# A change to a kernel

A Trainium2 kernel in raw Bass. Each change is traced through the code before it is run; then its result is given, and at the end why.

## The inputs

From the reference program:

~~~python
kernel_name = 'mk_decoder_preln_d1_seqx_r8_217c9c'
~~~

The reference program's inputs, by name, type and shape:

~~~text
x: float32 [64, 128, 128]
ctx_1024: float32 [64, 77, 128]
mask_BxSxS2_if1: int32 [64, 128, 77]
L0_attn_Wq: float32 [128, 128]
L0_attn_Wk: float32 [128, 128]
L0_attn_Wv: float32 [128, 128]
L0_attn_Wff: float32 [128, 128]
L0_attn_bff: float32 [128]
L0_xattn_Wq: float32 [128, 128]
L0_xattn_bq: float32 [128]
L0_xattn_Wk: float32 [128, 128]
L0_xattn_bk: float32 [128]
L0_xattn_Wv: float32 [128, 128]
L0_xattn_bv: float32 [128]
L0_xattn_Wo: float32 [128, 128]
L0_xattn_bo: float32 [128]
L0_ffn_Wp: float32 [128, 128]
L0_ffn_sim_matrix: float32 [8, 128]
L0_ffn_temperature: float32 []
L0_ffn_W1: float32 [8, 128, 512]
L0_ffn_b1: float32 [8, 512]
L0_ffn_W2: float32 [8, 512, 128]
L0_ffn_b2: float32 [8, 128]
~~~

## The kernel

This version passes the check below. Parts that the changes do not touch are left out, as marked.

~~~python
import concourse.bass as bass
from concourse import mybir
from contextlib import ExitStack
F32 = mybir.dt.float32
F32R = mybir.dt.float32r
BF16 = mybir.dt.bfloat16
I32 = mybir.dt.int32
U32 = mybir.dt.uint32
ALU = mybir.AluOpType
ACT = mybir.ActivationFunctionType
AX = mybir.AxisListType
B, S, D = 64, 128, 128
SC = 77
H, DH = 16, 8
E, F = 8, 512
NS = 4
NB = B // NS
T = NS * S
# ... lines 19 to 26 left out
MASKED = -(2.0 ** 100)
LN_EPS = 1e-5
TS = 512
TQ = TS // 128
DW = D + 2
# ... lines 32 to 37 stand in the diff
UNITS = 4 * NS
LEAD = 1
STEPS = UNITS + LEAD + 2
BANK = {"q": 0, "k": 0, "cq": 1, "ck": 1, "m": 0, "cm": 0}
VW = 32
class Steps:
    def __init__(self, sem, per, base=0):
        self.sem, self.per, self.base = sem, per, base
    def val(self, block, k=None):
        return block * self.per + (self.base + (self.per if k is None else k))
def program(nc, x, ctx_in, mask, Wq, Wk, Wv, Wff, bff, xWq, xbq, xWk, xbk, xWv, xbv, xWo, xbo,
            Wp, WpT, sim, temp, W1, b1, W2, b2, out):
    ctx = ExitStack()
    with ctx:
        def sb(name, shape, dt=F32):
            return ctx.enter_context(nc.sbuf_tensor(name, shape, dt))
        def pb(name, shape):
            return ctx.enter_context(nc.psum_tensor(name, shape, F32))
        def sem(name, per=1):
            return Steps(ctx.enter_context(nc.semaphore(name)), per)
        def dram(name, shape, dt=F32):
            return nc.dram_tensor(name, shape, dt, kind="Internal").ap()
# ... lines 60 to 66 stand in the diff
        xs_d = dram("xs_d", [SLOTS, DW])
        ident = sb("ident", [128, 128])
        identb = sb("identb", [128, 128], BF16)
        mhalf = sb("mhalf", [128, NS])
        iota8 = sb("iota8", [128, E])
        w_q, w_k, w_v, w_ff = (sb(n, [128, 128]) for n in ("w_q", "w_k", "w_v", "w_ff"))
        cw_q, cw_k, cw_v, cw_o = (sb(n, [128, 128]) for n in ("cw_q", "cw_k", "cw_v", "cw_o"))
        bff_b, bo_b = sb("bff_b", [128, D]), sb("bo_b", [128, D])
        bv_b = sb("bv_b", [SC, D])
        bq_c, bk_c = sb("bq_c", [128, 1]), sb("bk_c", [128, 1])
        wp_n = sb("wp_n", [128, 128])
        wpx = sb("wpx", [128, D + E])
        sim_n, sim_u, sim_j = sb("sim_n", [E, D]), sb("sim_u", [E, D]), sb("sim_j", [E, D])
        sim_sq_sum, sim_ss, sim_rn = sb("sim_sq_sum", [E, 1]), sb("sim_ss", [E, 1]), sb("sim_rn", [E, 1])
        simT = sb("simT", [128, E])
        temp_b, itemp = sb("temp_b", [128, 1]), sb("itemp", [128, 1])
        tri, ones = sb("tri", [128, 128], BF16), sb("ones", [128, 128], BF16)
        base = sb("base", [128, E])
        big = sb("big", [128, 4, NS * H * VW])
        vaug, cvaug = ([big[:, g + i].rearrange("p (s h w) -> p s h w", s=NS, h=H) for i in range(2)] for g in (0, 2))
        wf = big[:].rearrange("p a (e j f) -> p (a e) j f", e=E // 4, j=2)
        tab = sb("tab", [128, 2, NT], I32)
        phase_a = ctx.enter_context(ExitStack())
        def sa(name, shape, dt=F32):
            return phase_a.enter_context(nc.sbuf_tensor(name, shape, dt))
        def pair(name, shape, dt=F32):
            return [sa(f"{name}{i}", shape, dt) for i in range(2)]
        xin, xagain = sa("xin", [128, NS, D]), sa("xagain", [128, NS, D])
        cin = sa("cin", [SC, NS, D])
        mk = sa("mk", [128, NS, SC], I32)
        mbias = pair("mbias", [128, NS, SC], BF16)
        xres, x2, x3 = (sa(n, [128, NS, D]) for n in ("xres", "x2", "x3"))
        x2res = pair("x2res", [128, NS, D])
        xn = {n: sa(f"xn_{n}", [128, NS, D]) for n in ("1", "2", "3")}
        xnT = {n: sa(f"xnT_{n}", [128, T]) for n in ("1", "2", "3")}
# ... lines 102 to 107 left out
        parts = {n: sa(f"parts_{n}", [128, 3, T], BF16) for n in ("q", "k", "cq")}
        parts["ck"] = sa("parts_ck", [128, 3, TC], BF16)
        parts["m"] = parts["cm"] = sa("parts_m", [H, 3, T], BF16)
        rest = {n: sa(f"rest_{n}", [128, T]) for n in ("q", "k", "cq")}
        rest["ck"] = sa("rest_ck", [128, TC])
        rest["m"] = rest["cm"] = sa("rest_m", [H, T])
        qs, cqs = pair("qs", [KM, HG, T], BF16), pair("cqs", [KM, HG, T], BF16)
        ks, cks = pair("ks", [KM, H, T], BF16), pair("cks", [KM, H, TC], BF16)
        negm = {n: sa(f"negm_{n}", [128, NS, 2, HG]) for n in ("m", "cm")}
        probs = [sa(f"probs{i}", [128, T]) for i in range(3)]
        oT = dict.fromkeys("sc", sa("oT", [128, NS, T]))
        rden = {n: sa(f"rden_{n}", [128, NS, H]) for n in ("s", "c")}
        on = dict.fromkeys("sc", sa("on", [128, NS, H, DH]))
        onT = dict.fromkeys("sc", sa("onT", [128, T]))
        sq_junk = sa("sq_junk", [128, NS, D])
# ... lines 123 to 127 left out
        dv, ev, den = (sa(n, [128, NS]) for n in ("dv", "ev", "den"))
        eq1, eq2, pos = (sa(n, [128, NS, E]) for n in ("eq1", "eq2", "pos"))
        here = [sa(f"here{k}", [128, NS, E]) for k in range(2)]
        chosen = sa("chosen", [128, NS, E], BF16)
# ... lines 132 to 138 stand in the diff
        sc_a = [pb(f"sc_a{i}", [128, 512]) for i in range(2)]
        pv = [pb(f"pv{i}", [128, 512]) for i in range(2)]
        wb = [pb(f"wb{i}", [128, 512]) for i in range(2)]
        const_in = sem("const_in")
        ident_ok = sem("ident_ok")
        preset = {n: sem(f"preset_{n}") for n in ("k", "ck", "v", "cv")}
        ones_in = sem("ones_in", 32)
        gate_set, gate_mm, gate_ev = sem("gate_set"), sem("gate_mm"), sem("gate_ev")
        xa_in = sem("xa_in", 16)
        x_in, c_in, mk_in = sem("x_in", 16), sem("c_in", 16), sem("mk_in", 16)
# ... lines 149 to 154 left out
        ONE = ("x1T", "x2T", "x3T", "cT", "q", "k", "v", "cq", "ck", "cv", "m", "cm", "onT_s", "onT_c",
# ... lines 156 to 161 left out
        part1 = {n: sem(f"{n}_part1") for n in ("q", "k", "cq", "ck", "m", "cm")}
        part2 = {n: sem(f"{n}_part2") for n in part1}
        part3 = {n: sem(f"{n}_part3") for n in part1}
        dumped = {n: sem(f"{n}_dumped", 48) for n in ("q", "k", "cq", "ck")}
        dumped["m"], dumped["cm"] = sem("m_dumped", 16), sem("cm_dumped", 16)
        stacked = {n: sem(f"{n}_stacked", 16 if n in ("q", "cq") else 32) for n in part1}
        max_f = {n: sem(f"{n}_sc_filled", UNITS) for n in ("m", "cm")}
        max_ok = {n: sem(f"{n}_max_ok", UNITS) for n in ("m", "cm")}
        st_f = {n: sem(f"st_{n}_filled", UNITS) for n in ("s", "c")}
        exp_ok = {n: sem(f"exp_{n}_ok", UNITS) for n in ("s", "c")}
        pv_ok = {n: sem(f"pv_{n}_ok", UNITS) for n in ("s", "c")}
        oT_ok = {n: sem(f"oT_{n}_ok", NS) for n in ("s", "c")}
        rden_ok = {n: sem(f"rden_{n}_ok", NS) for n in ("s", "c")}
        ss_ok = sem("ss_ok", 2)
# ... lines 176 to 182 stand in the diff
        CONSTS = [(w_q, Wq), (w_k, Wk), (w_v, Wv), (w_ff, Wff), (cw_q, xWq), (cw_k, xWk), (cw_v, xWv), (cw_o, xWo),
                  (bff_b, bff.unsqueeze(0).broadcast_to([128, D])), (bo_b, xbo.unsqueeze(0).broadcast_to([128, D])),
                  (bv_b, xbv.unsqueeze(0).broadcast_to([SC, D])),
                  (bq_c, xbq.unsqueeze(1)), (bk_c, xbk.unsqueeze(1)), (wp_n, Wp), (wpx[:, 0:D], WpT), (sim_n, sim),
                  (temp_b, temp.unsqueeze(0).broadcast_to([128, 1]))]
        empty = oT["c"][:].rearrange("p s q -> p (s q)")[:, 0:TQ * DW].rearrange("p (c w) -> p c w", c=TQ)
        scrap = xn["1"][:].rearrange("p s d -> p (s d)")
        widths = dict(cnt=E, tls=E, ends=E, rest_rows=E, base_i=E, past=NT, skip=NT, tab_f=2 * NT, more=E * (B * S // TS))
        at = {n: sum(list(widths.values())[:k]) for k, n in enumerate(widths)}
        cnt, tls, ends, rest_rows, base_i, past, skip, tab_f, more = (scrap[:, at[n]:at[n] + w] for n, w in widths.items())
        base_i, tab_f = base_i.bitcast(I32), tab_f.rearrange("p (k i) -> p k i", k=2)
        more = more.rearrange("p (e k) -> p e k", e=E)
        def on_(b):
            return not isinstance(b, int) or 0 <= b < NB
        def steps(engine, body, after={}):
            for t in range(-3, 4):
                body(t, t % 2)
                if t in after:
                    after[t]()
            with engine.Fori(4, NB - 4, 2) as t:
                body(t, 0)
                body(again(engine, t, 1), 1)
            for t in range(NB - 4, NB + 4):
                body(t, t % 2)
                if t in after:
                    after[t]()
        def again(engine, t, ahead=0):
            if isinstance(t, int):
                return t + ahead
            copy = engine.alloc_register()
            engine.reg_add(copy, t, ahead)
            return engine.snap(copy, min_val=t.min_val + ahead, max_val=t.max_val + ahead)
        def wait_block(engine, s, b, k=None):
            if on_(b):
                engine.wait_ge(s.sem, s.val(b, k))
        with nc.Block() as block:
            @block.sync
            def _(sp):
# ... lines 221 to 223 left out
                def dump(n, b):
# ... lines 225 to 227 left out
                    if n in ("q", "cq"):
                        runs = [(0, 3, p[:, 0:1, :].broadcast_to([128, 3, cols])),
                                (3, 5, p[:, 1:2, :].broadcast_to([128, 2, cols])), (5, 6, p[:, 2:3, :])]
# ... lines 231 to 234 left out
                def stack(n, b, dst):
                    sp.wait_ge(dumped[n].sem, dumped[n].val(b))
                    if n in ("k", "ck") and isinstance(b, int) and b < 2:
                        sp.wait_ge(preset[n].sem, b + 1)
                        cols = dst.shape[2] // NS
                        for g in range(NG):
                            sp.dma_start(dst[KR + 3 * g:KR + 3 * (g + 1), g * HG:(g + 1) * HG, :]
                                         .rearrange("c j (s k) -> c (j s) k", k=cols),
                                         ones[0:3, 0:cols].unsqueeze(1).broadcast_to([3, HG * NS, cols])).then_inc(ones_in.sem, 16)
                    if n in ("q", "cq"):
                        view = stk[n].rearrange("c (i g j) t -> (c i g) j t", i=DH, g=NG)
                        sp.dma_start(dst[0:KR, :, :], view).then_inc(stacked[n].sem, 16)
                    else:
                        view = stk[n].rearrange("c (i g j) t -> g (c i) j t", i=DH, g=NG)
                        for g in range(NG):
                            sp.dma_start(dst[g:KR:NG, g * HG:(g + 1) * HG, :], view[g]).then_inc(stacked[n].sem, 16)
                def fold(n, b, dst):
# ... lines 252 to 255 left out
                    for g in range(NG):
                        sp.dma_start(dst[KR + 3 * g:KR + 3 * g + 3, :, :], view[g]).then_inc(stacked[n].sem, 16)
                def body(t, par):
                    if on_(t):
                        wait_block(sp, filled["cT"], t - 1)
                        sp.dma_start(cin[:], ctx_v[t]).then_inc(c_in.sem, 16)
                        wait_block(sp, mb_ok, t - 1)
                        sp.dma_start(mk[:], mask_v[t]).then_inc(mk_in.sem, 16)
                        wait_block(sp, xres_ok, t - 1)
                        sp.dma_start(xagain[:], x_v[t]).then_inc(xa_in.sem, 16)
                    if on_(t - 1):
                        for n, dst in (("cq", cqs), ("ck", cks)):
                            wait_block(sp, st_f["c"], t - 3)
                            stack(n, t - 1, dst[1 - par])
                    if on_(t - 2):
# ... lines 271 to 277 stand in the diff
                    if on_(t):
                        wait_block(sp, stacked["ck"], t - 1)
                        sp.nop(nofuse=True)
                        dump("ck", t)
                    if on_(t + 3):
                        wait_block(sp, ln_ok["1"], t + 2)
                        sp.dma_start(xin[:], x_v[t + 3]).then_inc(x_in.sem, 16)
# ... lines 285 to 290 left out
                    if on_(t):
                        dump("cq", t)
                steps(sp, body, {-3: constants})
                sp.wait_ge(pv_ok["s"].sem, pv_ok["s"].val(NB - 1))
                sp.wait_ge(pv_ok["c"].sem, pv_ok["c"].val(NB - 1))
                sp.dma_start(wf[:, :, 0, :], W1.rearrange("e d f -> d e f")).then_inc(w_in.sem, 16)
                for e in range(E):
                    sp.dma_start(wf[:, e, 1, :].rearrange("p (c d) -> p c d", c=FC), W2[e].rearrange("(c f) d -> f c d", f=128))\
# ... lines 299 to 301 left out
                for e in range(E):
                    end = sp.value_load(base_i[0:1, e:e + 1], min_val=0, max_val=E * REGION - TS)
                    sp.dma_start(xs_d[bass.ds(end, TS)].rearrange("(p c) w -> p c w", c=TQ), empty).then_inc(fill_st.sem, 16)
# ... lines 305 to 307 left out
                sp.wait_ge(x3_st.sem, x3_st.val(NB - 1))
            @block.gpsimd
            def _(pool):
                fill = xrow[:, :, 0, :]
                nc.gpsimd.memset(ident[:], 0.0).then_inc(ident_ok.sem, 1)
# ... lines 313 to 317 left out
                for m in (ident, identb):
                    nc.gpsimd.affine_select(out=m[:], in_=m[:], compare_op=ALU.not_equal, fill=1.0, base=0,
                                            pattern=[[-1, 128]], channel_multiplier=1).then_inc(ident_ok.sem, 1)
                nc.gpsimd.affine_select(out=tri[:], in_=ones[:], compare_op=ALU.is_gt, fill=0.0, base=0,
# ... lines 322 to 330 stand in the diff
                    pool.wait_ge(ln_ve[n].sem, ln_ve[n].val(b))
                    nc.gpsimd.tensor_tensor(out=lnrs[n][:], in0=lnve[n][:], in1=mhalf[:], op=ALU.pow)\
                        .then_inc(ln_rs[n].sem, 1)
                def residual(dst, src, bias, done):
                    nc.gpsimd.tensor_tensor(out=dst[:], in0=src[:], in1=bias[:].unsqueeze(1).broadcast_to([128, NS, D]),
                                            op=ALU.add).then_inc(done.sem, 1)
# ... lines 337 to 340 left out
                def enlist(b):
# ... lines 342 to 344 left out
                    for c in range(2 * NS):
                        nc.gpsimd.indirect_dma_start(out=xs_d, in_=xrow[:, c // 2, c % 2, :], in_offset=None,
                                                     out_offset=bass.IndirectOffsetOnAxis(ap=slot_i[:, c:c + 1], axis=0))\
                            .then_inc(listed.sem, 16)
                def body(t, par):
                    if on_(t):
                        wait_block(pool, drained["y_s"], t - 1)
                        pool.wait_ge(xa_in.sem, xa_in.val(t))
                        residual(xres, xagain, bff_b, xres_ok)
                    if on_(t - 2):
                        third("cm", t - 2)
                    if on_(t - 1):
                        wait_block(pool, drained["y_c"], t - 3)
                        pool.wait_ge(drained["y_s"].sem, drained["y_s"].val(t - 1))
                        residual(x2res[1 - par], x2, bo_b, x2res_ok)
# ... lines 360 to 365 left out
                    if on_(t):
                        third("ck", t)
# ... lines 368 to 378 left out
                    if on_(t):
                        third("cq", t)
                        wait_block(pool, st_f["c"], t - 2)
                        pool.wait_ge(mk_in.sem, mk_in.val(t))
# ... lines 383 to 389 left out
                def numbers():
# ... lines 391 to 394 left out
                    nc.gpsimd.iota(iota_r[:], pattern=[[REGION, E]], base=0, channel_multiplier=0,
                                   allow_small_or_imprecise_dtypes=True).then_inc(iotas.sem, 1)
                    nc.gpsimd.iota(iota_k[:], pattern=[[TS, S * B // TS]], base=0, channel_multiplier=0,
                                   allow_small_or_imprecise_dtypes=True).then_inc(iotas.sem, 1)
                    nc.gpsimd.iota(iota_t[:], pattern=[[1, NT]], base=0, channel_multiplier=0,
                                   allow_small_or_imprecise_dtypes=True).then_inc(iotas.sem, 1)
                    zeros(cks, "ck")
                def spare_tiles():
# ... lines 403 to 415 stand in the diff
            @block.scalar
            def _(act):
                for dst, src in CONSTS[1::2]:
                    act.dma_start(dst[:], src).then_inc(const_in.sem, 16)
                act.wait_ge(const_in.sem, 16 * len(CONSTS))
                def evac(dst, n, b, bank, cols=T, rows=128):
# ... lines 422 to 457 left out
                def body(t, par):
                    def in_x(u):
# ... lines 460 to 463 left out
                        if u == 6 and on_(t - 2):
                            first("cm", t - 2)
                        if u == 8 and on_(t - 2):
                            second("cm", t - 2)
# ... lines 468 to 473 left out
                        if u == 11 and on_(t):
                            wait_block(act, dumped["ck"], t - 1)
                            first("ck", t, bk_c)
# ... lines 477 to 480 left out
                        if u == 13 and on_(t):
                            second("ck", t)
                    def in_y(u):
                        if 0 <= u < 0 + NS and on_(t - 3):
                            if u == 0:
                                wait_block(act, rows_ok, t - 4)
                            normalise("3", t - 3, x3, u - 0)
# ... lines 488 to 501 left out
                        if u in (10, 11) and on_(t - 3):
# ... lines 503 to 505 left out
                            for k in range(2):
                                s, a = 2 * half + k, (D + E) * k
                                i = nc.scalar.activation(sq_junk[:, s, :], wb[half][:, a:a + D], ACT.Square,
# ... lines 509 to 527 left out
                def gate():
# ... lines 529 to 531 left out
                    nc.scalar.activation(wpx[:, D:D + E], wb[0][:, 0:E], ACT.Copy).then_inc(gate_ev.sem, 1)
                steps(act, body, {-1: gate})
            @block.vector
            def _(dve):
# ... lines 536 to 546 left out
                def stats(n, b, src):
# ... lines 548 to 556 left out
                    nc.vector.tensor_scalar(lnve[n][:], lnmv[n][:, :, 1], LN_EPS, None, ALU.add).then_inc(ln_ve[n].sem, 1)
# ... lines 558 to 561 left out
                def remainder(n, b, bias=None):
# ... lines 563 to 567 left out
                    else:
                        i = nc.vector.scalar_tensor_tensor(out=r[:], in0=src, scalar=bias[:, 0:1], in1=p[:, 0, :],
                                                           op0=ALU.add, op1=ALU.subtract)
# ... lines 571 to 574 left out
                def maxima(n, b, cols, between):
                    for u in range(STEPS):
                        if on_(b) and u < UNITS:
                            s, half, g = u // 4, u // 2 % 2, u % 2
                            dve.wait_ge(max_f[n].sem, max_f[n].val(b, u + 1))
                            nc.vector.tensor_reduce(out=negm[n][:, s, g, 4 * half:4 * half + 4],
                                                    in_=sc_m[u % 2][:, 0:4 * cols].rearrange("p (j k) -> p j k", j=4),
                                                    op=ALU.max, axis=AX.X, negate=True).then_inc(max_ok[n].sem, 1)
                        between(u)
                def divide(n, b, s):
# ... lines 585 to 589 left out
                    nc.vector.tensor_tensor(out=on[n][:, s], in0=v[:, :, 0:DH],
                                            in1=rden[n][:, s, :].unsqueeze(2).broadcast_to([128, H, DH]),
                                            op=ALU.mult).then_inc(drained[k].sem, 1)
                def add_residual(n, b, res, dst):
# ... lines 594 to 597 left out
                    nc.vector.tensor_tensor(out=dst[:], in0=wb[1][:].rearrange("p (s d) -> p s d", s=NS), in1=res[:],
                                            op=ALU.add).then_inc(drained[k].sem, 1)
                    dve.wait_ge(drained[k].sem, drained[k].val(b))
                def choose(b):
# ... lines 602 to 622 left out
                    for eq, k in ((eq1, 0), (eq2, 1)):
                        i = nc.vector.tensor_tensor(out=eq[:], in0=iota8[:].unsqueeze(1).broadcast_to([128, NS, E]),
                                                    in1=top_f[:, :, k:k + 1].broadcast_to([128, NS, E]), op=ALU.is_equal)
                    i.then_inc(gate_step.sem, 1)
                    dve.wait_ge(gate_step.sem, gate_step.val(b, 4))
                    nc.vector.tensor_tensor(out=chosen[:], in0=eq1[:], in1=eq2[:], op=ALU.add).then_inc(gate_step.sem, 1)
                    for s in range(NS):
                        dve.wait_ge(gate_step.sem, gate_step.val(b, 5 + s))
                        nc.vector.tensor_tensor(out=before[:, s + 1, :], in0=before[:, s, :], in1=chosen[:, s, :],
                                                op=ALU.add).then_inc(gate_step.sem, 1)
                def rows(b):
                    nc.vector.tensor_scalar(tok[:], tok[:], float(T), None, ALU.add).then_inc(rows_ok.sem, 1)
                    dve.wait_ge(listed.sem, listed.val(b - 1))
                    dve.wait_ge(ln_ok["3"].sem, ln_ok["3"].val(b))
                    for k in range(2):
                        i = nc.vector.tensor_copy(xrow[:, :, k, 0:D], xn["3"][:])
                    i.then_inc(rows_ok.sem, 1)
                def weigh(b):
                    dve.wait_ge(ev_ok.sem, ev_ok.val(b))
                    nc.vector.tensor_scalar(den[:], ev[:], 1.0, None, ALU.add).then_inc(gate_step.sem, 1)
# ... lines 643 to 648 left out
                    nc.vector.tensor_copy(xrow[:, :, :, D + 1], pr[:].rearrange("p k s -> p s k")).then_inc(gate_step.sem, 1)
                def route(b):
                    dve.wait_ge(filled["rank"].sem, filled["rank"].val(b))
                    rank = wb[0][:, 0:NS * E].rearrange("p (s e) -> p s e", s=NS)
                    nc.vector.tensor_tensor(out=pos[:], in0=rank, in1=base[:].unsqueeze(1).broadcast_to([128, NS, E]),
                                            op=ALU.add).then_inc(gate_step.sem, 1)
                    dve.wait_ge(gate_step.sem, gate_step.val(b, 14))
                    nc.vector.tensor_tensor(out=base[:], in0=base[:], in1=wb[0][:, NS * E:(NS + 1) * E], op=ALU.add)\
# ... lines 657 to 659 left out
                    i.then_inc(gate_step.sem, 1)
                    dve.wait_ge(gate_step.sem, gate_step.val(b, 15))
                    for k in range(2):
                        i = nc.vector.tensor_reduce(out=slot_f[:, :, k], in_=here[k][:], op=ALU.add, axis=AX.X)
# ... lines 664 to 670 stand in the diff
                def body(t, par):
                    def in_x(u):
                        if u == 0 and on_(t + 2):
                            shift("1", t + 2)
                        if u < NS and on_(t - 3):
                            divide("c", t - 3, u)
                        if u == 5 and on_(t - 1):
# ... lines 678 to 680 left out
                            nc.vector.tensor_tensor(
                                out=cvaug[1 - par][0:SC, :, :, 0:DH],
                                in0=wb[0][0:SC, :].rearrange("p (s h i) -> p s h i", s=NS, h=H),
                                in1=bv_b[:].rearrange("p (h i) -> p h i", h=H).unsqueeze(1).broadcast_to([SC, NS, H, DH]),
                                op=ALU.add).then_inc(drained["cv"].sem, 1)
                        if u == 6 and on_(t - 4):
                            rows(t - 4)
                        if u == 7 and on_(t - 2):
                            remainder("cm", t - 2)
                        if u == 8 and on_(t - 3):
                            wait_block(dve, x3_st, t - 4)
                            add_residual("c", t - 3, x2res[1 - par], x3)
                        if u == 9 and on_(t - 3):
                            stats("3", t - 3, x3)
# ... lines 695 to 698 left out
                        if u == 12 and on_(t):
                            remainder("ck", t, bk_c)
# ... lines 701 to 707 left out
                    def in_y(u):
# ... lines 709 to 718 left out
                        if u == 11 and on_(t + 3):
                            dve.wait_ge(x_in.sem, x_in.val(t + 3))
# ... lines 721 to 726 left out
                        if u == 18 and on_(t):
                            remainder("cq", t, bq_c)
                    maxima("m", t + 1, S, in_x)
                    t = again(dve, t)
                    maxima("cm", t - 1, SC, in_y)
                dve.wait_ge(iotas.sem, 2)
                def gate():
# ... lines 734 to 736 left out
                    nc.vector.tensor_tensor_reduce(out=sim_j[:], in0=sim_n[:], in1=sim_n[:], scale=1.0, scalar=0.0,
                                                   op0=ALU.mult, op1=ALU.add, accum_out=sim_sq_sum[:]).then_inc(gate_set.sem, 1)
# ... lines 739 to 742 left out
                steps(dve, body, {-2: gate, -1: lambda: ones_beside(cvaug, "cv", SC)})
# ... lines 744 to 749 left out
                step(nc.vector.tensor_copy(base_i, base[:]))
                step(nc.vector.tensor_tensor(out=cnt, in0=base[:], in1=iota_r[:], op=ALU.subtract))
                step(nc.vector.tensor_tensor(out=more, in0=cnt.unsqueeze(2).broadcast_to([128, E, S * B // TS]),
                                             in1=iota_k[:].unsqueeze(1).broadcast_to([128, E, S * B // TS]), op=ALU.is_gt))
                step(nc.vector.tensor_reduce(out=tls, in_=more, op=ALU.add, axis=AX.X))
                step(nc.vector.tensor_copy(ends[:, 0:1], tls[:, 0:1]))
                for e in range(1, E):
                    step(nc.vector.tensor_tensor(out=ends[:, e:e + 1], in0=ends[:, e - 1:e], in1=tls[:, e:e + 1], op=ALU.add))
                step(nc.vector.tensor_scalar(rest_rows, tls, -float(TS), float(REGION), ALU.mult, ALU.add))
                step(nc.vector.memset(tab_f[:, 0, :], 0.0))
                step(nc.vector.tensor_scalar(tab_f[:, 1, :], iota_t[:], float(TS), None, ALU.mult))
# ... lines 761 to 766 left out
                nc.vector.tensor_copy(tab[:], tab_f[:]).then_inc(tab_ok.sem, 1)
            @block.tensor
            def _(pe):
# ... lines 770 to 772 left out
                def claim(bank, n, b, k=None):
                    if user[bank] is not None:
                        last, value = user[bank]
                        pe.wait_ge(drained[last].sem, value)
# ... lines 777 to 792 left out
                def scores(n, b, u, qst, kst, cols, bias):
                    s, half, g = u // 4, u // 2 % 2, u % 2
                    if u >= 2:
                        pe.wait_ge(max_ok[n].sem, max_ok[n].val(b, u - 1))
# ... lines 797 to 820 left out
                def values(n, b, u, va, last):
# ... lines 822 to 825 left out
                    elif u % 4 == 0:
                        wait_block(pe, oT_ok[last[0]], last[1], s + 3)
# ... lines 828 to 832 left out
                def beside(attn, maxi, between):
                    for u in range(STEPS):
                        if maxi and u < UNITS:
                            scores(maxi[0], maxi[1], u, *maxi[2:])
                        if attn:
                            n, b, qst, kst, va, cols, bias, last = attn
# ... lines 839 to 843 left out
                def maxima_T(n, b):
                    pe.wait_ge(max_ok[n].sem, max_ok[n].val(b))
# ... lines 846 to 860 left out
                def body(t, par):
                    if on_(t - 1):
                        user[0], user[1] = ("x2T", drained["x2T"].val(t - 1)), ("cq", drained["cq"].val(t - 1))
                    def in_x(u):
# ... lines 865 to 877 left out
                        if u == 10 and on_(t + 2):
                            pe.wait_ge(drained["x1T"].sem, drained["x1T"].val(t + 2))
                            product("q", t + 2, w_q[:], xnT["1"][:], T)
                        if u == 9 and on_(t):
                            pe.wait_ge(c_in.sem, c_in.val(t))
                            transposes("cT", t, 1, [cin[:, s, :] for s in range(NS)], 128)
                        if u == 13 and on_(t + 2):
                            product("k", t + 2, w_k[:], xnT["1"][:], T)
                        if u == 11 and on_(t):
                            pe.wait_ge(drained["cT"].sem, drained["cT"].val(t))
                            product("ck", t, cw_k[:], cT[:], TC)
# ... lines 889 to 897 left out
                    def in_y(u):
# ... lines 899 to 902 left out
                        if u == 4 and on_(t + 2):
                            by_token("v", t + 2, 0, xnT["1"], w_v[:], D, S)
# ... lines 905 to 911 left out
                        if u in (10, 11) and on_(t - 3):
# ... lines 913 to 916 left out
                            for k in range(2):
                                s = 2 * half + k
                                i = nc.tensor.matmul(wb[half][:, (D + E) * k:(D + E) * (k + 1)], xnT["3"][:, s * S:(s + 1) * S],
# ... lines 920 to 924 left out
                        if u == 17 and on_(t):
                            pe.wait_ge(drained["x2T"].sem, drained["x2T"].val(t))
                            product("cq", t, cw_q[:], xnT["2"][:], T)
                    attn = maxi = None
                    wait_block(pe, max_ok["cm"], t - 2)
                    if on_(t):
                        pe.wait_ge(drained["v"].sem, drained["v"].val(t))
                        pe.wait_ge(stacked["m"].sem, stacked["m"].val(t))
                        attn = ("s", t, qs[par], ks[par], vaug[par], S, None, ("c", t - 3))
                    if on_(t + 1):
                        for n in ("q", "k"):
                            pe.wait_ge(stacked[n].sem, stacked[n].val(t + 1))
                        if isinstance(t, int) and t + 1 < 2:
                            pe.wait_ge(ones_in.sem, ones_in.val(t + 1))
                        maxi = ("m", t + 1, qs[1 - par], ks[1 - par], S, None)
# ... lines 940 to 942 left out
                    wait_block(pe, max_ok["m"], t + 1)
                    if on_(t - 2):
                        pe.wait_ge(drained["cv"].sem, drained["cv"].val(t - 2))
                        pe.wait_ge(stacked["cm"].sem, stacked["cm"].val(t - 2))
                        attn = ("c", t - 2, cqs[par], cks[par], cvaug[par], SC, mbias[par], ("s", t))
                    if on_(t - 1):
                        for n in ("cq", "ck"):
                            pe.wait_ge(stacked[n].sem, stacked[n].val(t - 1))
# ... lines 951 to 953 left out
                        maxi = ("cm", t - 1, cqs[1 - par], cks[1 - par], SC, mbias[1 - par])
                    beside(attn, maxi, in_y)
                def gate():
                    pe.wait_ge(drained[user[0][0]].sem, user[0][1])
                    pe.wait_ge(gate_set.sem, 6)
                    nc.tensor.transpose(wb[0][:, 0:E], sim_u[:], ident[0:E, 0:E]).then_inc(gate_mm.sem, 1)
                    pe.wait_ge(gate_ev.sem, 1)
                    nc.tensor.matmul(wb[0][:, 0:E], wp_n[:], simT[:], start=True, stop=True).then_inc(gate_mm.sem, 1)
# ... lines 962 to 974 stand in the diff
    wh, wl, vh, vl = ([sa(f"{n}{i}", [128, F], F32R) for i in range(2)] for n in ("wh", "wl", "vh", "vl"))
    xg = [sa(f"xg{i}", [128, TQ, DW]) for i in range(2)]
    number = [sa(f"number{i}", [128, TQ], I32) for i in range(2)]
    weight = [sa(f"weight{i}", [128, TQ]) for i in range(2)]
    row = [sa(f"row{i}", [128, TQ], I32) for i in range(2)]
    bias = [sa(f"bias{i}", [128, FC]) for i in range(2)]
    bias2 = [sa(f"bias2_{i}", [128, 1]) for i in range(2)]
    xh, xl = ([sa(f"{n}{i}", [128, TS], F32R) for i in range(2)] for n in ("xh", "xl"))
    g = [sa(f"g{c}", [128, TS]) for c in range(FC)]
# ... lines 984 to 989 stand in the diff
    bias_in, bias2_in = ([sem(f"{n}{i}", 16) for i in range(2)] for n in ("bias_in", "bias2_in"))
    xT_f, xh_ok, xl_ok = sem("xT_f"), sem("xh_ok"), sem("xl_ok")
# ... lines 992 to 1002 stand in the diff
        body(NT // 2, 0)
    def ago(j, par, n):
        back = n // 2 + (1 if par < n % 2 else 0)
        return None if isinstance(j, int) and 2 * j + par < n else (j - back, (par - n) % 2)
    with nc.Block() as block:
        @block.sync
        def _(sp):
            def body(j, par):
                i = 2 * j + par
                two = ago(j, par, 2)
# ... lines 1013 to 1015 left out
                start = sp.value_load(tab[0:1, 1, bass.ds(i, 1)], min_val=0, max_val=SLOTS - TS)
                sp.dma_start(xg[par][:], xs_d[bass.ds(start, TS)].rearrange("(p c) w -> p c w", c=TQ))\
                    .then_inc(xg_in[par].sem, 16)
                e = sp.value_load(tab[0:1, 0, bass.ds(i, 1)], min_val=0, max_val=E - 1)
                if two:
                    sp.wait_ge(g_ok.sem, g_ok.val(i - 2))
                sp.dma_start(bias[par][:], b1[e]).then_inc(bias_in[par].sem, 16)
                if not isinstance(i, int) or i >= 1:
                    second_bias(*ago(j, par, 1))
            def second_bias(j, par):
                i = 2 * j + par
                e = sp.value_load(tab[0:1, 0, bass.ds(i, 1)], min_val=0, max_val=E - 1)
# ... lines 1028 to 1050 stand in the diff
                e = act.value_load(tab[0:1, 0, bass.ds(2 * j + par, 1)], min_val=0, max_val=E - 1)
                two = ago(j, par, 2)
                if two:
                    act.wait_ge(h_f.sem, h_f.val(2 * j + par - 2))
                    act.nop(nofuse=True)
                nc.scalar.activation(wh[par][:], wf[:, e, 0, :], ACT.Copy).then_inc(wh_ok.sem, 1)
            def high(j, par):
                act.wait_ge(xT_f.sem, xT_f.val(2 * j + par))
                two = ago(j, par, 2)
# ... lines 1060 to 1069 left out
            def body(j, par):
                i, one = 2 * j + par, ago(j, par, 1)
                nxt = (j, 1) if par == 0 else (j + 1, 0)
                more_tiles = not isinstance(i, int) or i < NT - 1
                act.wait_ge(bias_in[par].sem, bias_in[par].val(j))
                for c in range(FC):
                    act.wait_ge(h_f.sem, h_f.val(i, c + 1))
                    if one:
# ... lines 1078 to 1082 left out
                    if c == 1 and more_tiles:
                        high(*nxt)
                    if c == 1 and one:
                        add_b2(*one)
            split_w(0, 0)
# ... lines 1088 to 1093 stand in the diff
                i = 2 * j + par
                dve.wait_ge(xh_ok.sem, xh_ok.val(i))
                nc.vector.tensor_tensor(out=xl[par][:], in0=x_bank[:], in1=hi32(xh[par][:]), op=ALU.subtract)\
                    .then_inc(xl_ok.sem, 1)
            def split_w(j, par):
                e = dve.value_load(tab[0:1, 0, bass.ds(2 * j + par, 1)], min_val=0, max_val=E - 1)
                dve.wait_ge(wh_ok.sem, wh_ok.val(2 * j + par))
                nc.vector.tensor_tensor(out=wl[par][:], in0=wf[:, e, 0, :], in1=hi32(wh[par][:]), op=ALU.subtract)\
                    .then_inc(wl_ok.sem, 1)
            def split_v(j, par):
                i = 2 * j + par
                e = dve.value_load(tab[0:1, 0, bass.ds(i, 1)], min_val=0, max_val=E - 1)
                if ago(j, par, 2):
                    dve.wait_ge(w2_done.sem, w2_done.val(i - 2))
                nc.vector.tensor_copy(vh[par][:], wf[:, e, 1, :]).then_inc(vl_ok.sem, 1)
                dve.wait_ge(vl_ok.sem, vl_ok.val(i, 1))
                nc.vector.tensor_tensor(out=vl[par][:], in0=wf[:, e, 1, :], in1=hi32(vh[par][:]), op=ALU.subtract)\
# ... lines 1111 to 1115 left out
            def read_slots(j, par):
                dve.wait_ge(xg_in[par].sem, xg_in[par].val(j))
                if ago(j, par, 2):
                    dve.wait_ge(yo_ok.sem, yo_ok.val(2 * j + par - 2))
                nc.vector.tensor_copy(number[par][:], xg[par][:, :, D].bitcast(I32)).then_inc(read.sem, 1)
                nc.vector.tensor_copy(weight[par][:], xg[par][:, :, D + 1]).then_inc(read.sem, 1)
            def result(j, par):
                i = 2 * j + par
                dve.wait_ge(read.sem, read.val(i))
                two = ago(j, par, 2)
                if two:
                    dve.wait_ge(y_st[par].sem, y_st[par].val(two[0]))
                nc.vector.tensor_copy(row[par][:], number[par][:]).then_inc(yo_ok.sem, 1)
                dve.wait_ge(back_f.sem, back_f.val(i))
                nc.vector.tensor_tensor(out=yo[par][:], in0=t_bank[:].rearrange("p (c d) -> p c d", c=TQ),
                                        in1=weight[par][:].unsqueeze(2).broadcast_to([128, TQ, D]),
# ... lines 1132 to 1136 left out
            def body(j, par):
                one = ago(j, par, 1)
                nxt = (j, 1) if par == 0 else (j + 1, 0)
                more_tiles = not isinstance(j, int) or 2 * j + par < NT - 1
# ... lines 1141 to 1147 left out
                low_g(j, par, 3)
                if one:
                    result(*one)
                if more_tiles:
                    split_v(*nxt)
# ... lines 1153 to 1158 stand in the diff
                pe.wait_ge(xg_in[par].sem, xg_in[par].val(j))
                for c in range(TQ):
                    i = nc.tensor.transpose(x_bank[:, c * 128:(c + 1) * 128], xg[par][:, c, 0:D], ident[:])
                i.then_inc(xT_f.sem, 1)
            def back(j, par):
# ... lines 1164 to 1167 left out
                for c in range(TQ):
                    last = nc.tensor.transpose(t_bank[:, c * 128:(c + 1) * 128], yT[:, c * 128:(c + 1) * 128], ident[:])
                last.then_inc(back_f.sem, 1)
            def body(j, par):
                i, one = 2 * j + par, ago(j, par, 1)
                pe.wait_ge(wl_ok.sem, wl_ok.val(i))
                pe.wait_ge(xl_ok.sem, xl_ok.val(i))
                def up(c):
                    if one:
                        pe.wait_ge(g_ok.sem, g_ok.val(i - 1, 2 * c + 2))
                    w = slice(c * 128, (c + 1) * 128)
# ... lines 1179 to 1182 left out
                if one:
                    down(*one, 2)
                    rest(*one, 2)
                up(1)
                if one:
                    down(*one, 3)
                    rest(*one, 3)
                if not isinstance(i, int) or i < NT - 1:
# ... lines 1191 to 1196 left out
                if one:
                    back(*one)
                rest(j, par, 1)
            def down(j, par, c):
                i, o, w = 2 * j + par, y_banks[par][:], slice(c * 128, (c + 1) * 128)
                if c == 0:
                    pe.wait_ge(vl_ok.sem, vl_ok.val(i))
                if c == 0 and ago(j, par, 2):
# ... lines 1205 to 1212 left out
            front(0, 0)
            tiles(pe, body)
            for c in (2, 3):
                down(NT // 2, 0, c)
# ... lines 1217 to 1223 stand in the diff
    import numpy as np
    import concourse.bacc as bacc
    from concourse.bass_utils import run_bass_kernel_spmd
    by_place = np.array([h * DH + i for i in range(DH) for h in range(H)])
# ... lines 1228 to 1230 left out
    arrays = {
        "x": a(x), "ctx": a(ctx_1024), "mask": a(mask_BxSxS2_if1),
        "Wq": a(L0_attn_Wq).T[:, by_place], "Wk": a(L0_attn_Wk).T[:, by_place], "Wv": a(L0_attn_Wv).T,
        "Wff": a(L0_attn_Wff).T[by_slot], "bff": a(L0_attn_bff),
        "xWq": a(L0_xattn_Wq).T[:, by_place], "xbq": a(L0_xattn_bq)[by_place],
        "xWk": a(L0_xattn_Wk).T[:, by_place], "xbk": a(L0_xattn_bk)[by_place],
        "xWv": a(L0_xattn_Wv).T, "xbv": a(L0_xattn_bv), "xWo": a(L0_xattn_Wo).T[by_slot], "xbo": a(L0_xattn_bo),
        "Wp": a(L0_ffn_Wp), "WpT": a(L0_ffn_Wp).T, "sim": a(L0_ffn_sim_matrix),
        "temp": a(L0_ffn_temperature).reshape(1),
        "W1": a(L0_ffn_W1), "b1": a(L0_ffn_b1).reshape(E, FC, 128).transpose(0, 2, 1), "W2": a(L0_ffn_W2), "b2": a(L0_ffn_b2),
# ... lines 1241 to 1247 left out
    out = nc.dram_tensor(_OUT[0], _OUT[1], F32, kind="ExternalOutput").ap()
    program(nc, *args, out)
    result = run_bass_kernel_spmd(nc, [fed], core_ids=[0])
    return result.results[0][_OUT[0]][:B * S].reshape(B, S, D)
~~~

## The check

Each version is built for the chip and then run in the instruction-level simulator with its race detector on. The run must end, and the outputs must be finite and agree with the reference within bounds. A version can fail by a data race, a semaphore race, a deadlock, NaN or inf, wrong values, a read of memory that it has not written, or a refusal by the build. The simulator fills memory that was never written with NaN and refuses most reads of bytes that still belong to an earlier tile.

## Change 1, to the kernel above

~~~diff
--- before.py
+++ after.py
@@ -32,6 +32,9 @@
 REGION = B * S + TS
 NT = 2 * B * S // TS + E - 1
 SPARE = E - 1
+RP = B * S // 128
+MC = 8
+MW = RP // MC
 SLOTS = E * REGION + SPARE * TS
 ROUTE = 17
 L2_EPS2 = 1e-24
@@ -60,7 +63,9 @@
         x_v = x.rearrange("(n s) p d -> n p s d", s=NS)
         ctx_v = ctx_in.rearrange("(n s) p d -> n p s d", s=NS)
         mask_v = mask.rearrange("(n s) p k -> n p s k", s=NS)
-        out_v = out[0:B * S].rearrange("(n s p) d -> n p s d", s=NS, p=S)
+        x3_d = dram("x3_d", [B * S, D])
+        y12_d = dram("y12_d", [2 * B * S + TS, D])
+        x3_v = x3_d.rearrange("(n s p) d -> n p s d", s=NS, p=S)
         stk = {"q": dram("stk_q", [NPAIR, D, T], BF16), "k": dram("stk_k", [NPAIR, D, T], BF16),
                "cq": dram("stk_cq", [NPAIR, D, T], BF16), "ck": dram("stk_ck", [NPAIR, D, TC], BF16)}
         mscr = {"m": dram("mscr", [3, H, T], BF16), "cm": dram("cmscr", [3, H, T], BF16)}
@@ -132,7 +137,7 @@
         before = sa("before", [128, NS + 1, E], BF16)
         slot_f, slot_i = sa("slot_f", [128, NS, 2]), sa("slot_i", [128, NS * 2], I32)
         iota_r, iota_k, iota_t = sa("iota_r", [128, E]), sa("iota_k", [128, S * B // TS]), sa("iota_t", [128, NT])
-        tok = sa("tok", [128, NS])
+        tok = sa("tok", [128, NS, 2])
         xrow = sa("xrow", [128, NS, 2, DW])
         pr = sa("pr", [128, 2, NS])
         sc_m = [pb(f"sc_m{i}", [128, 512]) for i in range(2)]
@@ -176,7 +181,7 @@
         ssc_ok, rn_ok, gs_ok, dv_ok, ev_ok, slot_ok, fill_ok = (
             sem(n) for n in ("ssc_ok", "rn_ok", "gs_ok", "dv_ok", "ev_ok", "slot_ok", "fill_ok"))
         gate_step = sem("gate_step", ROUTE)
-        listed = Steps(sem("listed").sem, 16 * 2 * NS, 16 * 2 * NS)
+        listed = Steps(sem("listed").sem, 16 * 2 * NS, 16 * SPARE)
         x3_st, rows_ok = sem("x3_st", 16), sem("rows_ok", 2)
         tab_ok, table_step, iotas = sem("tab_ok"), sem("table_step"), sem("iotas")
         w_in, fill_st = sem("w_in", 16), sem("fill_st", 16)
@@ -271,7 +276,7 @@
                         fold("cm", t - 2, cqs[par])
                     if on_(t - 3):
                         sp.wait_ge(drained["y_c"].sem, drained["y_c"].val(t - 3))
-                        sp.dma_start(out_v[t - 3], x3[:]).then_inc(x3_st.sem, 16)
+                        sp.dma_start(x3_v[t - 3], x3[:]).then_inc(x3_st.sem, 16)
                     if on_(t + 2):
                         dump("q", t + 2)
                         dump("k", t + 2)
@@ -322,9 +327,9 @@
                                         pattern=[[1, 128]], channel_multiplier=-1).then_inc(ident_ok.sem, 1)
                 nc.gpsimd.iota(base[:], pattern=[[REGION, E]], base=0, channel_multiplier=0,
                                allow_small_or_imprecise_dtypes=True).then_inc(iotas.sem, 1)
-                nc.gpsimd.iota(tok[:], pattern=[[S, NS]], base=-T, channel_multiplier=1,
+                nc.gpsimd.iota(tok[:], pattern=[[S, NS], [B * S, 2]], base=-T, channel_multiplier=1,
                                allow_small_or_imprecise_dtypes=True).then_inc(iotas.sem, 1)
-                nc.gpsimd.iota(xrow[:, :, 0, D].bitcast(I32), pattern=[[1, TQ]], base=B * S, channel_multiplier=TQ)\
+                nc.gpsimd.iota(xrow[:, :, 0, D].bitcast(I32), pattern=[[1, TQ]], base=2 * B * S, channel_multiplier=TQ)\
                     .then_inc(fill_ok.sem, 1)
                 pool.wait_ge(fill_ok.sem, 1)
                 def power(n, b):
@@ -403,13 +408,11 @@
                     for k in range(SPARE):
                         lo = E * REGION + k * TS
                         pool.dma_start(xs_d[lo:lo + TS].rearrange("(p c) w -> p c w", c=TQ), fill).then_inc(listed.sem, 16)
-                    pool.dma_start(out[B * S:B * S + TS].rearrange("(p c) d -> p c d", c=TQ), xrow[:, :, 0, 0:D])\
-                        .then_inc(listed.sem, 16)
                 def empty_tile():
                     pool.wait_ge(drained["oTT_c"].sem, drained["oTT_c"].val(NB - 1))
                     nc.gpsimd.memset(empty, 0.0).then_inc(fill_ok.sem, 1)
                     pool.wait_ge(fill_ok.sem, 2)
-                    nc.gpsimd.iota(empty[:, :, D].bitcast(I32), pattern=[[1, TQ]], base=B * S, channel_multiplier=TQ)\
+                    nc.gpsimd.iota(empty[:, :, D].bitcast(I32), pattern=[[1, TQ]], base=2 * B * S, channel_multiplier=TQ)\
                         .then_inc(fill_ok.sem, 1)
                 steps(pool, body, {-3: lambda: zeros(ks, "k"), -2: numbers, -1: spare_tiles, NB + 2: empty_tile})
                 pool.wait_ge(listed.sem, listed.val(NB - 1))
@@ -664,7 +667,7 @@
                     i.then_inc(gate_step.sem, 1)
                     dve.wait_ge(gate_step.sem, gate_step.val(b, 16))
                     dve.wait_ge(rows_ok.sem, rows_ok.val(b, 1))
-                    nc.vector.tensor_copy(xrow[:, :, :, D].bitcast(I32), tok[:].unsqueeze(2).broadcast_to([128, NS, 2]))\
+                    nc.vector.tensor_copy(xrow[:, :, :, D].bitcast(I32), tok[:])\
                         .then_inc(gate_step.sem, 1)
                     dve.wait_ge(listed.sem, listed.val(b - 1))
                     nc.vector.tensor_copy(slot_i[:], slot_f[:].rearrange("p s k -> p (s k)")).then_inc(slot_ok.sem, 1)
@@ -962,13 +965,16 @@
                     pe.wait_ge(gate_ev.sem, 2)
                 steps(pe, body, {-1: gate})
         phase_a.close()
-        phase_b(nc, ctx, sb, sem, dict(ident=ident, tab=tab, wf=wf, xs_d=xs_d, out=out, b1=b1, b2=b2,
+        phase_b(nc, ctx, sb, sem, dict(ident=ident, tab=tab, wf=wf, big=big, xs_d=xs_d, x3_d=x3_d, y12_d=y12_d, out=out, b1=b1, b2=b2,
+                                       loaded=[x_in, xa_in, c_in, mk_in] + [stacked[n] for n in ("q", "k", "cq", "ck")],
+                                       summed=[max_ok["m"], max_ok["cm"]], gate_st=stacked["m"],
                                        h_banks=[sc_m[0][:], sc_m[1][:], sc_a[0][:], sc_a[1][:]],
                                        y_banks=pv, x_bank=wb[0], t_bank=wb[1]))
 def phase_b(nc, ctx, sb, sem, a):
     ident, tab, wf = a["ident"], a["tab"], a["wf"]
     h_banks, y_banks, x_bank, t_bank = a["h_banks"], a["y_banks"], a["x_bank"], a["t_bank"]
     xs_d, out, b1, b2 = a["xs_d"], a["out"], a["b1"], a["b2"]
+    x3_d, y12_d = a["x3_d"], a["y12_d"]
     phase = ctx.enter_context(ExitStack())
     def sa(name, shape, dt=F32):
         return phase.enter_context(nc.sbuf_tensor(name, shape, dt))
@@ -984,6 +990,9 @@
     gh, gl = ([sa(f"{n}{c}", [128, TS], F32R) for c in range(FC)] for n in ("gh", "gl"))
     yT = sa("yT", [128, TS])
     yo = [sa(f"yo{i}", [128, TQ, D]) for i in range(2)]
+    x3a = sa("x3a", [128, RP, D])
+    y1a = a["big"][:].rearrange("p a w -> p (a w)").rearrange("p (c d) -> p c d", d=D)
+    y2a = sa("y2a", [128, RP, D])
     wh_ok, wl_ok, vl_ok = sem("wh_ok"), sem("wl_ok"), sem("vl_ok", 2)
     xg_in, y_st = ([sem(f"{n}{i}", per) for i in range(2)] for n, per in (("xg_in", 16), ("y_st", 16 * TQ)))
     read = sem("read", 2)
@@ -992,11 +1001,18 @@
     h_f, gl_ok, w2_done = (sem(n, FC) for n in ("h_f", "gl_ok", "w2_done"))
     g_ok = sem("g_ok", 2 * FC)
     yT_ok, back_f, yo_ok = sem("yT_ok"), sem("back_f"), sem("yo_ok", 2)
+    def follow(old, per):
+        return Steps(old.sem, per, old.val(NB - 1))
+    y12_in = [follow(s, 32) for s in a["loaded"]]
+    first_sum, both_sum = (follow(s, 1) for s in a["summed"])
+    x3_in, out_st = follow(a["gate_st"], 16), sem("out_st", 16)
     def hi32(ap):
         return ap.bitcast(F32)
-    def tiles(engine, body):
+    def tiles(engine, body, begun=None):
         body(0, 0)
         body(0, 1)
+        if begun:
+            begun()
         with engine.Fori(1, NT // 2) as j:
             body(j, 0)
             body(j, 1)
@@ -1028,23 +1044,29 @@
                 if ago(j, par, 2):
                     sp.wait_ge(yT_ok.sem, yT_ok.val(i - 2))
                 sp.dma_start(bias2[par][:], b2[e].unsqueeze(1)).then_inc(bias2_in[par].sem, 16)
-            tiles(sp, body)
+            def residual():
+                sp.dma_start(x3a[:], x3_d.rearrange("(p c) d -> p c d", c=RP)).then_inc(x3_in.sem, 16)
+            tiles(sp, body, residual)
             second_bias(NT // 2, 0)
+            for par, last in ((0, NT // 2), (1, NT // 2 - 1)):
+                sp.wait_ge(y_st[par].sem, y_st[par].val(last))
+            y1_v = y12_d[0:B * S].rearrange("(p c) d -> p c d", c=RP)
+            y2_v = y12_d[B * S:2 * B * S].rearrange("(p c) d -> p c d", c=RP)
+            for m in range(MC):
+                c = slice(m * MW, (m + 1) * MW)
+                sp.dma_start(y1a[:, c, :], y1_v[:, c, :]).then_inc(y12_in[m].sem, 16)
+                sp.dma_start(y2a[:, c, :], y2_v[:, c, :]).then_inc(y12_in[m].sem, 16)
         @block.gpsimd
         def _(pool):
             def body(j, par):
-                i, one = 2 * j + par, ago(j, par, 1)
+                i = 2 * j + par
                 pool.wait_ge(yo_ok.sem, yo_ok.val(i))
-                if one:
-                    pool.wait_ge(y_st[one[1]].sem, y_st[one[1]].val(one[0]))
                 pool.nop(nofuse=True)
                 for c in range(TQ):
-                    nc.gpsimd.indirect_dma_start(out=out, in_=yo[par][:, c, :], in_offset=None, compute_op=ALU.add,
+                    nc.gpsimd.indirect_dma_start(out=y12_d, in_=yo[par][:, c, :], in_offset=None,
                                                  out_offset=bass.IndirectOffsetOnAxis(ap=row[par][:, c:c + 1], axis=0))\
                         .then_inc(y_st[par].sem, 16)
             tiles(pool, body)
-            for par, last in ((0, NT // 2), (1, NT // 2 - 1)):
-                pool.wait_ge(y_st[par].sem, y_st[par].val(last))
         @block.scalar
         def _(act):
             def split_w(j, par):
@@ -1088,6 +1110,12 @@
             high(0, 0)
             tiles(act, body)
             add_b2(NT // 2, 0)
+            out_v = out.rearrange("(p c) d -> p c d", c=RP)
+            for m in range(MC):
+                c = slice(m * MW, (m + 1) * MW)
+                act.wait_ge(both_sum.sem, both_sum.val(m))
+                act.dma_start(out_v[:, c, :], x3a[:, c, :]).then_inc(out_st.sem, 16)
+            act.wait_ge(out_st.sem, out_st.val(MC - 1))
         @block.vector
         def _(dve):
             def low(j, par):
@@ -1153,6 +1181,15 @@
                     read_slots(*nxt)
             tiles(dve, body)
             result(NT // 2, 0)
+            dve.wait_ge(x3_in.sem, x3_in.val(0))
+            for m in range(MC):
+                c = slice(m * MW, (m + 1) * MW)
+                dve.wait_ge(y12_in[m].sem, y12_in[m].val(0))
+                nc.vector.tensor_tensor(out=y1a[:, c, :], in0=y1a[:, c, :], in1=x3a[:, c, :], op=ALU.add)\
+                    .then_inc(first_sum.sem, 1)
+                dve.wait_ge(first_sum.sem, first_sum.val(m))
+                nc.vector.tensor_tensor(out=x3a[:, c, :], in0=y1a[:, c, :], in1=y2a[:, c, :], op=ALU.add)\
+                    .then_inc(both_sum.sem, 1)
         @block.tensor
         def _(pe):
             def front(j, par):
@@ -1217,7 +1254,7 @@
                 rest(NT // 2, 0, c)
             back(NT // 2, 0)
     phase.close()
-_OUT = ("out_dram", (B * S + TS, D))
+_OUT = ("out_dram", (B * S, D))
 def kernel(x, ctx_1024, mask_BxSxS2_if1, L0_attn_Wq, L0_attn_Wk, L0_attn_Wv, L0_attn_Wff, L0_attn_bff, L0_xattn_Wq,
            L0_xattn_bq, L0_xattn_Wk, L0_xattn_bk, L0_xattn_Wv, L0_xattn_bv, L0_xattn_Wo, L0_xattn_bo, L0_ffn_Wp,
            L0_ffn_sim_matrix, L0_ffn_temperature, L0_ffn_W1, L0_ffn_b1, L0_ffn_W2, L0_ffn_b2):
~~~

### Trace

1. The diff, in order.
   - Constants: RP = 8192/128 = 64, MC = 8, MW = 8.
   - DRAM: new `x3_d` [8192,128] and `y12_d` [16896,128]; `x3_v` replaces `out_v` in phase A.
   - `tok` becomes [128,NS,2]. The `listed` base becomes 16*SPARE.
   - The x3 store, the iotas of `tok`, the fill numbers (base 2*B*S) and the copy into `xrow` column D change. The zeroing DMA of out's tail goes.
   - Phase B receives old semaphores through `follow`. `x3a`, `y2a` and `y1a` (over `big`) are added.
   - SP loads x3 after two tiles, and y1/y2 at the end. Pool loses its wait on the previous tile, its accumulate and its final waits.
   - DVE gains 16 adds. ACT stores `out` in 8 pieces. `_OUT` loses its TS rows.

2. `listed`: is the new base right? `spare_tiles` now issues SPARE = 7 DMAs, so 112 counts; before it was 8, so 128. `listed.val(-1)` = -128 + 112 + 128 = 112, met exactly by the seven stores. Block 0 gives 240 after eight scatters, and block 15 gives 2160. The counts agree.

3. Row numbers. `pattern=[[S, NS], [B * S, 2]], base=-T` gives 128s + 8192k + p - 512. `rows(0)` adds 512, so block 0 holds 128s + p + 8192k. Block 7 adds 3584, and block 15 tops at 8191 and 16383. All are exact in fp32. The copy has [128,4,2] on both sides and converts to I32. `iotas` still gets one increment from this iota, so `dve.wait_ge(iotas.sem, 2)` keeps its meaning. The x3 row order `(n s p)` matches the same numbering.

4. Does every row of `y12_d` that is read get written? Each token has a k=0 and a k=1 row, each enlisted once, and each goes through one tile. Fill rows carry 16384 + 4p + c, at most 16895, within 16896. The rows read, 0 to 16383, are the real ones. The old accumulate needed a start value; the plain write does not, so dropping the zeroing leaves nothing unwritten.

5. `y_st`. NT = 32 + 7 = 39, so parity 0 has j = 0..19 and parity 1 has j = 0..18. SP waits for `y_st[0].val(19)` = 64*20 = 1280 and `y_st[1].val(18)` = 64*19 = 1216. Those are all increments. The loads of y12 therefore follow every scatter in completion, as the DMA page of the Trainium skill requires for dependent DMAs.

6. Buffers without the removed Pool wait. For `row[par]` and `yo[par]`, DVE executes `dve.wait_ge(y_st[par].sem, y_st[par].val(two[0]))` before writing. Tile 2 waits for 64 on parity 0, tile 20 waits for tile 18, and tile 38 for tile 36. `number` and `weight` are not read by Pool. Each semaphore has only one tile in flight, because the next `yo_ok` of that parity follows this wait. No buffer is overwritten early.

7. Can tiles i and i+1 write the same `y12_d` row? Real rows are unique. Dump rows are not: a spare tile writes 16384..16895, and two neighbouring spare tiles write the same 512 rows. With the wait on `y_st[one[1]]` gone, result(i+1) waits only for tile i-1, so nothing printed orders scatter i+1 after completion of scatter i. Both come from Pool, and the DMA page of the Trainium skill says a common queue does not order writes. Values are unaffected: dump rows are never read and only plain writes go there. Whether this is reported depends on how indirect targets are followed. The passing code already has four unordered scatters per tile on `out`, and eight per block on `xs_d`, so whole-tensor overlap on indirect writes is not reported; there, though, the actual rows were distinct. This stays open as the one real exposure.

8. `follow`. `x_in`, `xa_in`, `c_in` and `mk_in` end at 16*16 = 256, so `y12_in[m].val(0)` = 0 + 256 + 32 = 288, met by the two loads of 16. `stacked` q and cq also end at 256, k and ck at 512, giving 544. `loaded` has eight entries for MC = 8. `stacked["m"]` ends at 512, and `x3_in` = 528. `max_ok` ends at 256: `first_sum.val(0)` = 257, val(7) = 264, and `both_sum` likewise. All old waits lie in the phase A block and ask for at most the old ends, and every old increment of these was consumed there by a wait for the full count. No wait can be met by the wrong increment.

9. `y1a` over `big`. Size: 4*4*16*32 = 8192 floats, against RP*D = 8192. `wf` lies on the same bytes. Its last readers are ACT for `wh`, and DVE for `wl`, `vh` and `vl` of tile 38. `wh_ok` is waited for by DVE, `wl_ok` and `vl_ok` by PE, then `back_f` leads to `yo_ok`, to Pool, to `y_st[0]` at 1280 and to SP. The loads into `y1a` come after all of them.

10. x3 path. SP ends phase A with `x3_st.val(NB - 1)`, so `x3_d` is complete. SP issues the x3a load after tiles 0 and 1, and it writes a fresh allocation. DVE waits `x3_in` before its first add.

11. The adds. For m=0, DVE waits 288, writes y1a columns 0..7, waits `first_sum` 257, then writes x3a columns 0..7. For m=4, columns 32..39; for m=7, columns 56..63. The same-engine read-after-write is covered by a semaphore, as the VectorE page asks. Both inputs start at partition 0, legal in SBUF. ACT waits `both_sum` for its chunk, stores it, and finally waits `out_st` 16*8 = 128. Later DVE writes touch other columns. SP, Pool, DVE and ACT form a chain with no back edge.

12. Space. The two new buffers add 64 KiB. Printed persistent tensors make about 43 KiB and printed phase B ones about 60 KiB, so near 167 KiB before the few unseen lines, well below roughly 208. Final shape: `out` [8192,128], fully covered by eight column chunks, with the host slice unchanged.

13. Weighing. Counts, aliasing, coverage and layout close. The riskiest new access is the scatter of tile i+1 to shared dump rows of `y12_d`, which no printed line orders. It can harm no result, and would fail only if the detector compares actual indirect rows. For the rows that matter, the closing lines are the distinct `tok` numbers and SP's two final `y_st` waits. A pass is the likelier forecast, with a data race as the alternative.

Verdict before the run: it passes the check (chance of passing: 69 in 100).

### Result

The version failed with a data race.

~~~text
RaceCondition: Single-core race (core 0)
WRITE(y12_d) without proper synchronization with prior op WRITE(y12_d) that updates y_st0 to 1120, but this WRITE only waited on y_st0 >= 1088. Both are SDMA packets (numbered per (queue, engine) ring, over the whole run, in the order their producers registered them): prior is packet #272 on SWDGE queue 0 (qPoolDynamic) engine 9; current is packet #275 on SWDGE queue 0 (qPoolDynamic) engine 0: different SDMA engines of one queue, and nothing but a waited semaphore orders packets across engines. Remedy: wait the earlier DMA's semaphore before issuing the later one, or keep every packet of one d [cut]
Prior Instruction I-13749 :  PL DMACopy out=[dt.float32@y12_d_set:[[128, 16896], [1, 128]]] in=[dt.float32@yo0_set+128:[[512, 128], [1, 128]], dt.int32@row0_set+1:[[4, 128], [1, 1]], R[Pool_last_index_13747]] queue=qPoolDynamic mode=Copy oob_is_err=True cce_op=AluOpType.bypass single_packet=False ant_dge_precooked=False  update:S[y_st0]+=16
Current Instruction I-13766 :  PL DMACopy out=[dt.float32@y12_d_set:[[128, 16896], [1, 128]]] in=[dt.float32@yo1_set:[[512, 128], [1, 128]], dt.int32@row1_set:[[4, 128], [1, 1]], R[Pool_last_index_13764]] queue=qPoolDynamic mode=Copy oob_is_err=True cce_op=AluOpType.bypass single_packet=False ant_dge_precooked=False  update:S[y_st1]+=16
~~~

## Trying a fix

Step 7 names this fault. The prior write is column 1 of `yo0` in tile 34, taking `y_st0` to 64*17 + 32 = 1120; the current write is column 0 of `yo1`, which has seen only 1088, tile 32's end. The removed `y_st[one[1]]` wait ordered them. The message's remedy is cut. Parity-separated dump rows keep the overlap that the change wanted.

~~~diff
--- before.py
+++ after.py
@@ -65,5 +65,5 @@
         mask_v = mask.rearrange("(n s) p k -> n p s k", s=NS)
         x3_d = dram("x3_d", [B * S, D])
-        y12_d = dram("y12_d", [2 * B * S + TS, D])
+        y12_d = dram("y12_d", [2 * B * S + 2 * TS, D])
         x3_v = x3_d.rearrange("(n s p) d -> n p s d", s=NS, p=S)
         stk = {"q": dram("stk_q", [NPAIR, D, T], BF16), "k": dram("stk_k", [NPAIR, D, T], BF16),
@@ -330,5 +330,5 @@
                 nc.gpsimd.iota(tok[:], pattern=[[S, NS], [B * S, 2]], base=-T, channel_multiplier=1,
                                allow_small_or_imprecise_dtypes=True).then_inc(iotas.sem, 1)
-                nc.gpsimd.iota(xrow[:, :, 0, D].bitcast(I32), pattern=[[1, TQ]], base=2 * B * S, channel_multiplier=TQ)\
+                nc.gpsimd.iota(xrow[:, :, 0, D].bitcast(I32), pattern=[[2, TQ]], base=2 * B * S, channel_multiplier=2 * TQ)\
                     .then_inc(fill_ok.sem, 1)
                 pool.wait_ge(fill_ok.sem, 1)
@@ -413,5 +413,5 @@
                     nc.gpsimd.memset(empty, 0.0).then_inc(fill_ok.sem, 1)
                     pool.wait_ge(fill_ok.sem, 2)
-                    nc.gpsimd.iota(empty[:, :, D].bitcast(I32), pattern=[[1, TQ]], base=2 * B * S, channel_multiplier=TQ)\
+                    nc.gpsimd.iota(empty[:, :, D].bitcast(I32), pattern=[[2, TQ]], base=2 * B * S, channel_multiplier=2 * TQ)\
                         .then_inc(fill_ok.sem, 1)
                 steps(pool, body, {-3: lambda: zeros(ks, "k"), -2: numbers, -1: spare_tiles, NB + 2: empty_tile})
@@ -981,5 +981,5 @@
     wh, wl, vh, vl = ([sa(f"{n}{i}", [128, F], F32R) for i in range(2)] for n in ("wh", "wl", "vh", "vl"))
     xg = [sa(f"xg{i}", [128, TQ, DW]) for i in range(2)]
-    number = [sa(f"number{i}", [128, TQ], I32) for i in range(2)]
+    number = [sa(f"number{i}", [128, TQ]) for i in range(2)]
     weight = [sa(f"weight{i}", [128, TQ]) for i in range(2)]
     row = [sa(f"row{i}", [128, TQ], I32) for i in range(2)]
@@ -1154,5 +1154,10 @@
                 if two:
                     dve.wait_ge(y_st[par].sem, y_st[par].val(two[0]))
-                nc.vector.tensor_copy(row[par][:], number[par][:]).then_inc(yo_ok.sem, 1)
+                if par == 0:
+                    numbered = nc.vector.tensor_copy(row[par][:], number[par][:])
+                else:
+                    numbered = nc.vector.scalar_tensor_tensor(out=row[par][:], in0=number[par][:], scalar=float(2 * B * S - 1),
+                                                              in1=number[par][:], op0=ALU.is_gt, op1=ALU.add)
+                numbered.then_inc(yo_ok.sem, 1)
                 dve.wait_ge(back_f.sem, back_f.val(i))
                 nc.vector.tensor_tensor(out=yo[par][:], in0=t_bank[:].rearrange("p (c d) -> p c d", c=TQ),
~~~

Fill numbers become even, 16384 to 17406; odd tiles add one to them and leave real numbers alone. Neighbouring tiles then share no row, while tiles of one parity stay ordered through `y_st[par]` and `yo_ok`. The top row, 17407, fits 17408, and no count or SBUF size changes. The risks are the fp32 to int32 output of the new vector instruction, a left-out use of `number`, and a fault that the race hid. Chance of passing: 84 in 100.

The patched version passed the check.

The run confirms that the patched version passes, with the `y_st[one[1]]` wait still gone; it was not run on a chip. The patch cures the fault: even and odd tiles now dump to different rows. It gives up 512 more rows of `y12_d`. Only the end of the message's remedy is cut; its first form, to wait for the earlier DMA's semaphore, is printed in full. Restoring the Pool wait would be that remedy, at the cost of the overlap. The hunks were tested only together.

## Why change 1 failed

Deciding rule, from the message and the DMA page: a common queue does not order two writes to one row across engines; a waited completion semaphore does. The deleted Pool wait supplied it. Whole spare tiles meet only at equal c; unequal columns likely mean a partly filled tile whose fill starts at an unaligned `end`. On a chip the failing order would harm no result by the code: plain copies go to rows that neither `y1_v` nor `y2_v` reads.

The trace in hindsight. Step 7 found the place: "nothing printed orders scatter i+1 after completion of scatter i". It then left the matter open with "Whether this is reported depends on how indirect targets are followed", and step 13 turned harmless values into a likely pass. The check fails an unordered pair of writes to the same row, whatever reads it.

The printed code pointed to row-level tracking. The passing kernel's unordered scatters within a tile have distinct rows, while tiles, which share fill rows, were separated by exactly the wait that the change removes. Step 7 saw that distinctness and did not use it.

Step 7 also considered only neighbouring spare tiles. It missed the fill written at `xs_d[bass.ds(end, TS)]`, which puts the same numbers into partly filled tiles and can shift them across c. The recounts in steps 2, 5 and 8 hold: 112 and 2160; 1280 and 1216; 288, 544 and 528. The patched version passed with those counts untouched, and no second fault showed.

To carry over. When a wait between successive indirect scatters is removed, list every index that two of them can share, padding indices included; two writes to a shared row that no other wait or explicit drain orders fail this race check, even when nobody reads the row.
